# A change to a kernel

A Trainium2 kernel in raw Bass. Each change is traced through the code before it is run; then its result is given, and at the end why.

## The inputs

From the reference program:

~~~python
kernel_name = 'mk_adj_resnorm_d2_adj_r2_2f37e4'
_drawn_inputs = setup_inputs
def setup_inputs(seed: int=0):
    np.random.seed(seed)
    _w = jnp.asarray
    def _rec_inputs():
        import jax
        import jax.numpy as jnp
        _gk = jax.random.key(seed)
        x = -0.001003 + 1 * jax.random.normal(jax.random.fold_in(_gk, 1), (6144, 128), jnp.float32)
        _w = (1.0 + jnp.arange(6144, dtype=jnp.float32)) ** (-0.5)
        _w = _w / _w.mean()
        _pij = jnp.clip(0.000325521 * _w[:, None] * _w[None, :], 0.0, 1.0)
        _a = jax.random.uniform(jax.random.fold_in(_gk, 2), (6144, 6144)) < _pij
        adj = _a.astype(jnp.int32)
        return (x, adj)
    x, adj = _rec_inputs()
    def _L0_gnn_setup():
        import jax, jax.numpy as jnp
        import numpy as np
        M = 6144
        N = 6144
        D = 128
        TEMPERATURE = 0.07
        NEG_PAD = jnp.float32(-2 ** 32 + 1)
        key = jax.random.key(seed)
        k1, k2, k3, k4 = jax.random.split(key, 4)
        xx_anchor = jax.random.normal(k1, (M, D), dtype=jnp.float32)
        inp = jax.random.normal(k2, (N, D), dtype=jnp.float32)
        adj = (jax.random.uniform(k3, (M, N)) < 0.002).astype(jnp.int32)
        limit = jnp.sqrt(6.0 / (D + D)).astype(jnp.float32)
        weight = jax.random.uniform(k4, (D, D), minval=-limit, maxval=limit, dtype=jnp.float32)
        return {'xx_anchor': xx_anchor, 'input': inp, 'adj': adj, 'weight': weight}
    _L0_gnn_all = _L0_gnn_setup()
    _L0_gnn_in = {k: v for k, v in _L0_gnn_all.items() if k in ('input', 'weight')}
    del _L0_gnn_all
    def _L1_gnn_setup():
        import jax, jax.numpy as jnp
        import numpy as np
        NEG_INF = -9000000000000000.0
        LEAKY_SLOPE = 0.01
        key = jax.random.key(seed)
        k1, k2, k3, k4 = jax.random.split(key, 4)
        N, F = (4096, 128)
        inp = jax.random.normal(k1, (N, F), dtype=jnp.float32)
        adj = jax.random.randint(k2, (N, N), 0, 2, dtype=jnp.int32)
        gain = 1.414
        limW = gain * np.sqrt(6.0 / (F + F))
        W = jax.random.uniform(k3, (F, F), minval=-limW, maxval=limW, dtype=jnp.float32)
        lima = gain * np.sqrt(6.0 / (2 * F + 1))
        a = jax.random.uniform(k4, (2 * F, 1), minval=-lima, maxval=lima, dtype=jnp.float32)
        return {'input': inp, 'adj': adj, 'W': W, 'a': a}
    _L1_gnn_all = _L1_gnn_setup()
    _L1_gnn_in = {k: v for k, v in _L1_gnn_all.items() if k in ('W', 'a')}
    del _L1_gnn_all
    return {'x': x, 'adj': adj, 'L0_gnn_input': _L0_gnn_in['input'], 'L0_gnn_weight': _L0_gnn_in['weight'], 'L1_gnn_W': _L1_gnn_in['W'], 'L1_gnn_a': _L1_gnn_in['a']}
def setup_inputs(seed=0):
    import zlib
    import numpy as np
    out = dict(_drawn_inputs(seed))
    spreads = {}
    factors = {}
    for name, (base, spread) in spreads.items():
        noise = np.random.default_rng([zlib.crc32(name.encode()), seed]).standard_normal(out[name].shape)
        drawn = base * np.exp(spread * noise) if base else spread * noise
        out[name] = jnp.asarray(drawn.astype(out[name].dtype))
    for name, factor in factors.items():
        out[name] = (out[name] * factor).astype(out[name].dtype)
    return out
~~~

## The kernel

This version passes the check below. Parts that the changes do not touch are left out, as marked.

~~~python
from contextlib import ExitStack, contextmanager
import concourse.bass as bass
from concourse import mybir
P = 128
U = 3
W = 2 * U
SUB = 3
G = SUB * P
PIECES = 12
AHEAD = 3
RING = 3
V_STAGES = ((0, 1), (1, 2), (2, 4), (4, 7), (7, 9))
A_STAGES = ((9, 10), (10, 11), (11, 12))
V_PIECES = V_STAGES[-1][-1]
A_PIECES = PIECES - V_PIECES
TEMPERATURE = 0.07
SLOPE = 0.01
EPS = 1e-5
BIG = 2.0 ** 60
LEAST = -3.0e38
ALU = mybir.AluOpType
ACT = mybir.ActivationFunctionType
AX = mybir.AxisListType
# ... lines 24 to 27 left out
def graph_attention_kernel(nc, x, xT, adjT, feat, w0, w1, w1T, a, x1_dram, table, masks, out):
    N, D = feat.shape
    NG = N // G
    C = N // P
    PC = C // PIECES
    PER_RING = V_PIECES // RING
    TURNS = C // U
    DEN = D
    COLT, COLTS = D + 1, D + 2
    LATE = 2
    HW = D + 3
    ROWT = D + 3
    WX = D + 4
    PADROW = NG * N
    LOC = C + 2
# ... lines 43 to 48 left out
    with ExitStack() as ctx:
        def sb(name, shape, dt=F32):
            return ctx.enter_context(nc.sbuf_tensor(name, shape, dt))
        def pb(name, shape, dt=F32):
            return ctx.enter_context(nc.psum_tensor(name, shape, dt))
        def sem(name):
            return ctx.enter_context(nc.semaphore(name))
        ident = sb("ident", [P, P])
        before = sb("before", [P, P])
        shift = sb("shift", [P, P])
        steps = sb("steps", [P, P])
        ones = sb("ones", [P, P])
        mask_w = sb("mask_w", [P, P], BF16)
        zrow = sb("zrow", [1, 512], BF16)
# ... lines 63 to 98 left out
        V = sb("V", [P, C * HW])
        F = sb("F", [P, C * G], BF16)
        S = sb("S", [P, C * G])
# ... lines 102 to 105 left out
        M = sb("M", [P, G])
        mcol = sb("mcol", [P, SUB])
        mrow_t = sb("mrow_t", [P, SUB])
        rterm = sb("rterm", [P, 2, SUB])
        diag = sb("diag", [P, SUB, P])
        xT_sb = sb("xT_sb", [P, 2 * G])
# ... lines 112 to 120 left out
        mvs = sb("mvs", [P, NG * SUB, 2])
        rstd = sb("rstd", [P, NG * SUB])
        var = sb("var", [P, NG * SUB])
        half = sb("half", [P, NG * SUB], I32)
        rsq = sb("rsq", [P, NG * SUB])
        shifts = sb("shifts", [P, NG * SUB])
        xn = sb("xn", [P, SUB, D])
        xsum = sb("xsum", [P, NG])
        xmean = sb("xmean", [P, 1])
        hrow = sb("hrow", [P, SUB, HW])
        s1col = sb("s1col", [P, NG * SUB])
        ps_T = pb("ps_T", [P, U, P])
        ps_S = pb("ps_S", [P, U, 512])
        ps_O = pb("ps_O", [P, SUB, D + 1])
        ps_B = pb("ps_B", [P, G])
        ps_L = pb("ps_L", [P, 512])
        ps_X = pb("ps_X", [P, 512])
        s_load = sem("s_load")
        s_feat = sem("s_feat")
        s_ones = sem("s_ones")
        s_const = sem("s_const")
        s_vconst = sem("s_vconst")
        s_wx = sem("s_wx")
        s_w1x = sem("s_w1x")
        s_mean = sem("s_mean")
        s_meanc = sem("s_meanc")
        s_xmean = sem("s_xmean")
        s_scan = [sem(f"s_scan{b}") for b in range(RING)]
        s_piece_v = sem("s_piece_v")
        s_scan_a = sem("s_scan_a")
        s_occ_a = sem("s_occ_a")
        s_occ_free = sem("s_occ_free")
        s_tot = sem("s_tot")
        s_off = sem("s_off")
        s_bound = sem("s_bound")
        s_reach = sem("s_reach")
        s_pick = sem("s_pick")
        s_list = sem("s_list")
        s_small = sem("s_small")
        s_small_free = sem("s_small_free")
        s_apart = sem("s_apart")
        s_idx = sem("s_idx")
        s_gf = [sem(f"s_gf{u}") for u in range(U)]
        s_gm = [sem(f"s_gm{u}") for u in range(U)]
        s_feed = sem("s_feed")
        s_kst = sem("s_kst")
        s_tr = sem("s_tr")
        s_kt = sem("s_kt")
        s_fill = sem("s_fill")
        s_mst = sem("s_mst")
        s_raw = sem("s_raw")
        s_sc = sem("s_sc")
        s_max = sem("s_max")
        s_mT = sem("s_mT")
        s_diag = sem("s_diag")
        s_mb = sem("s_mb")
        s_dif = sem("s_dif")
        s_p = sem("s_p")
        s_pv = sem("s_pv")
        s_pre = sem("s_pre")
        s_q = sem("s_q")
        s_O = sem("s_O")
        s_O_free = sem("s_O_free")
        s_xn = sem("s_xn")
        s_xT = sem("s_xT")
        s_xTc = sem("s_xTc")
        s_h = sem("s_h")
        s_hc = sem("s_hc")
        s_st = sem("s_st")
        s_rstd = sem("s_rstd")
        s_norm = sem("s_norm")
        s_out = sem("s_out")
        feat_all = S[:, 0:C * D]
        xnT = qT
        diag_flat = xn
        y_all = scan_buf[:, :, :, :].rearrange("p b c i -> p (b c i)")[:, 0:NG * G].bitcast(F32)
        block = ctx.enter_context(nc.Block())
        def rounds(eng, layer, g):
            at = layer * (NG + 1)
            lo = eng.value_load(bounds[0:1, bass.ds(g + at, 1)], min_val=0, max_val=2 * NG * TURNS)
            hi = eng.value_load(bounds[0:1, bass.ds(g + at + 1, 1)], min_val=1, max_val=2 * NG * TURNS)
            return lo, hi
        @contextmanager
        def steps_of(eng, g):
            turn = eng.value_load(bounds[0:1, bass.ds(g, 1)], min_val=0, max_val=NG * TURNS)
            at = 2 * (NG + 1)
            lo = eng.value_load(bounds[0:1, bass.ds(g + at, 1)], min_val=0, max_val=NG * TURNS)
            hi = eng.value_load(bounds[0:1, bass.ds(g + at + 1, 1)], min_val=1, max_val=NG * TURNS)
            with eng.Fori(lo, hi) as j:
                yield j, nc.s_assert_within(
                    turn + (j - lo) * (W // U), 0, NG * TURNS - 1,
                    skip_runtime_bounds_check_because="a group has at most TURNS turns, TURNS even")
        def ring(eng, k):
            return eng.snap((k % TURNS) * U)
        def listed(eng, k, end=None):
            at = k if end is None else (k * -1) + (end - 1)
            return eng.snap(nc.s_assert_within(
                at, 0, NG * TURNS - 1, skip_runtime_bounds_check_because="a group has at most TURNS turns"))
        def backwards(eng, g):
            return eng.snap(nc.s_assert_within((g * -1) + (NG - 1), 0, NG - 1,
                                               skip_runtime_bounds_check_because="g runs to NG"))
        def apart(eng):
            eng.sem_inc(s_apart, 1)
        @block.sync
        def _(sp):
            def scan(g):
                for n in range(V_PIECES):
                    sp.wait_ge(s_piece_v, g * V_PIECES + n + 1)
                    sp.dma_start(scan_buf[:, n % RING, :, :],
                                 scan_src[bass.ds(g, 1), :, n * PC:(n + 1) * PC, :].rearrange("g p c i -> (g p) c i")
                                 ).then_inc(s_scan[n % RING], 16)
            def small(layer, g):
                if layer == 1:
                    sp.wait_ge(s_small, 32 * NG + 16 * g)
                elif not isinstance(g, int) or g > 0:
                    sp.wait_ge(s_small, 32 * g)
                apart(sp)
                sp.wait_ge(s_small_free, g + layer * NG + 1)
                apart(sp)
                at = bass.ds((g % 2) * G, G)
                if layer == 0:
                    sp.dma_start(xT_sb[:, at], xT_groups[bass.ds(g, 1), :, :].rearrange("g d i -> (g d) i")
                                 ).then_inc(s_small, 16)
                rows, group = (x_rows, g) if layer == 0 else (x1_rows, backwards(sp, g))
                sp.dma_start(xres[:, at].rearrange("p (s d) -> p s d", s=SUB),
                             rows[bass.ds(group, 1), :, :, :].rearrange("g p s d -> (g p) s d")).then_inc(s_small, 16)
# ... lines 247 to 274 left out
        def _(pool):
            nc.gpsimd.memset(ones[:, :], 1.0).then_inc(s_ones, 1)
            nc.gpsimd.memset(onesC[:, :], 1.0)
            nc.gpsimd.memset(big[:, :], BIG)
            nc.gpsimd.memset(zrow[:, :], 0.0)
            nc.gpsimd.memset(hrow[:, :, DEN:DEN + 1], 1.0)
            nc.gpsimd.iota(iota_s[:, :], [[1, U * P]], base=0, channel_multiplier=0, allow_small_or_imprecise_dtypes=True)
            nc.gpsimd.iota(iota_turn[:, :], [[P * U, TURNS]], base=0, channel_multiplier=0,
                           allow_small_or_imprecise_dtypes=True)
            nc.gpsimd.iota(place_i[:, :], [[P, W]], base=0, channel_multiplier=1)
            nc.gpsimd.memset(group_row[:, :], float(-PADROW))
            nc.gpsimd.memset(V[:, :].rearrange("p (r w) -> p r w", w=HW)[:, :, DEN:DEN + 1], 1.0)
            pool.wait_ge(s_ones, 1)
            for target, base, op in ((ident, 0, ALU.is_equal), (before, 0, ALU.is_gt), (shift, -1, ALU.is_equal)):
                nc.gpsimd.affine_select(out=target[:, :], in_=ones[:, :], pattern=[[1, P]], compare_op=op,
                                        fill=0.0, base=base, channel_multiplier=-1)
            nc.gpsimd.affine_select(out=local[:, C:C + 1], in_=ones[:, 0:1], pattern=[[0, 1]], compare_op=ALU.is_gt,
                                    fill=0.0, base=0, channel_multiplier=1).then_inc(s_const, 1)
            def fetch(layer, k, end=None):
                at = listed(pool, k, end)
                for u in range(U):
# ... lines 296 to 301 left out
                    pool.indirect_dma_start(
                        out=st_feat[:, u, 0:(D if layer == 0 else HW)], out_offset=None,
                        in_=(feat if layer == 0 else table),
                        in_offset=bass.IndirectOffsetOnAxis(idx[:, u, 0:1].bitcast(U32), 0)).then_inc(s_gf[u], 16)
                    if layer == 0:
                        pool.indirect_dma_start(
                            out=st_mask[:, u, :], out_offset=None, in_=adjT,
                            in_offset=bass.IndirectOffsetOnAxis(idx[:, u, 1:2].bitcast(U32), 0)).then_inc(s_gm[u], 16)
            def feed(layer, k):
                slot = ring(pool, k)
                w = D if layer == 0 else HW
                for u in range(U):
                    pool.wait_ge(s_pv, k * U + u + 1)
                    pool.wait_ge(s_gf[u], 16 * k + 16)
                    apart(pool)
                    last = nc.gpsimd.tensor_copy(V[:, bass.ds((slot + u) * HW, w)], st_feat[:, u, 0:w])
                    if layer == 0:
                        pool.wait_ge(s_gm[u], 16 * k + 16)
                        apart(pool)
                        last = nc.gpsimd.tensor_copy(F[:, bass.ds((slot + u) * G, G)], st_mask[:, u, :])
                    last.then_inc(s_feed, 1)
            pool.sem_inc(s_feed, U)
# ... lines 324 to 337 left out
        def _(act):
            act.sem_inc(s_mst, 16)
            act.sem_inc(s_st, 32)
            def load_piece(g, n):
                act.dma_start(scan_buf[:, RING, :, :],
                              scan_src[bass.ds(g, 1), :, n * PC:(n + 1) * PC, :].rearrange("g p c i -> (g p) c i")
                              ).then_inc(s_scan_a, 16)
            load_piece(0, V_PIECES)
            def weights():
                act.wait_ge(s_wx, 1)
                nc.scalar.copy(w1x[:, COLT:COLT + 1], ps_X[:, 1:2])
                nc.scalar.mul(w1x[:, COLTS:COLTS + 1], ps_X[:, 1:2], SLOPE)
                nc.scalar.copy(w1x[:, ROWT:ROWT + 1], ps_X[:, 0:1]).then_inc(s_w1x, 1)
                act.wait_ge(s_mean, 1)
                nc.scalar.mul(mean0[:, :], ps_X[:, 0:D], 1.0 / N).then_inc(s_meanc, 1)
            def scan(g, stage, load_next=True):
                if stage == 0:
                    act.wait_ge(s_occ_free, g + 1)
# ... lines 356 to 364 left out
                        apart(act)
                        if n < PIECES - 1:
                            load_piece(g, n + 1)
                        else:
                            load_piece(g + 1, V_PIECES)
            def exponentials(lo, hi, scale):
                with act.Fori(lo, hi) as k:
                    slot = ring(act, k)
                    act.wait_ge(s_dif, k + 2)
                    for u in range(U):
                        act.wait_ge(s_pv, k * U + u + 1 + C - U)
                        nc.scalar.activation(prob[:, u, :], S[:, bass.ds((slot + u) * G, G)], ACT.Exp,
                                             scale=scale).then_inc(s_p, 1)
            def scores(g):
                act.wait_ge(s_list, g + 1)
                apart(act)
                lo, hi = rounds(act, 0, g)
                act.wait_ge(s_pre, g + 1)
                nc.scalar.copy(qT[:, :], ps_B[:, :]).then_inc(s_q, 1)
                with act.Fori(lo, hi) as k:
                    slot = ring(act, k)
                    at = listed(act, k)
                    act.wait_ge(s_feed, k * U + 2 * U)
                    nc.scalar.copy(kst[:, :, :],
                                   V[:, bass.ds(slot * HW, U * HW)].rearrange("p (u w) -> p u w", u=U)[:, :, 0:D]
                                   ).then_inc(s_kst, 1)
                    act.wait_ge(s_tr, k + 1)
                    nc.scalar.copy(kT[:, :, :], ps_T[:, :, :]).then_inc(s_kt, 1)
                    act.wait_ge(s_mst, 16 * k + 16)
                    nc.scalar.activation(fill[:, :, :], F[:, bass.ds(slot * G, U * G)].rearrange("p (u i) -> p u i", u=U),
                                         ACT.Relu, scale=-BIG, bias=big[:, 0:1]).then_inc(s_fill, 1)
                    act.wait_ge(s_fill, k + 1)
                    act.dma_start(masks[bass.ds(at, 1), :, :, :].rearrange("t p u i -> (t p) u i"),
                                  fill[:, :, :]).then_inc(s_mst, 16)
                    for u in range(U):
                        act.wait_ge(s_raw, k * U + u + 1)
                        nc.scalar.copy(S[:, bass.ds((slot + u) * G, G)], ps_S[:, u, 0:G]).then_inc(s_sc, 1)
            def new_rows(g):
                act.wait_ge(s_xT, g + 1)
                nc.scalar.activation(xnT[:, :], ps_X[:, 0:G], ACT.Copy,
                                     accum_out=xsum[:, bass.ds(g, 1)]).then_inc(s_xTc, 1)
                act.wait_ge(s_h, g + 1)
                act.wait_ge(s_st, 32 * g + 32)
                hx = ps_X[:, 0:SUB * WX].rearrange("p (s w) -> p s w", s=SUB)
                nc.scalar.copy(hrow[:, :, 0:D], hx[:, :, 0:D])
                nc.scalar.copy(hrow[:, :, COLT:HW], hx[:, :, COLT:HW])
                nc.scalar.copy(s1col[:, bass.ds(g * SUB, SUB)], hx[:, :, ROWT:WX].rearrange("p s o -> p (s o)")
                               ).then_inc(s_hc, 1)
                act.wait_ge(s_hc, g + 1)
                act.dma_start(table_rows[bass.ds(g, 1), :, :, :].rearrange("g p s d -> (g p) s d"),
                              hrow[:, :, :]).then_inc(s_st, 16)
                act.dma_start(x1_rows[bass.ds(g, 1), :, :, :].rearrange("g p s d -> (g p) s d"),
                              xn[:, :, :]).then_inc(s_st, 16)
            def attend1(g):
                lo, hi = rounds(act, 1, g)
                act.wait_ge(s_mb, NG + g + 1)
                with act.Fori(lo, hi) as k:
                    slot = ring(act, k)
                    for u in range(U):
                        nc.scalar.activation(S[:, bass.ds((slot + u) * G, G)], ps_S[:, 0, 0:G], ACT.Identity,
                                             bias=V[:, bass.ds((slot + u) * HW + COLTS, 1)]).then_inc(s_sc, 1)
                exponentials(lo, hi, 1.0)
            def attend0(g, scans, scores_next, last=False):
                if scans:
                    scan(g + AHEAD, 0)
                exponentials(*rounds(act, 0, g), 1.0 / TEMPERATURE)
                if scans:
                    scan(g + AHEAD, 1)
                if scores_next:
                    scores(g + 1)
                if scans:
                    scan(g + AHEAD, 2, load_next=not last)
                new_rows(g)
            for g in range(AHEAD):
                if g == AHEAD - 1:
                    weights()
                    scores(0)
                for stage in range(len(A_STAGES)):
                    scan(g, stage)
            with act.Fori(0, NG - AHEAD - 1) as g:
                attend0(g, True, True)
            attend0(NG - AHEAD - 1, True, True, last=True)
            with act.Fori(NG - AHEAD, NG - 1) as g:
                attend0(g, False, True)
            attend0(NG - 1, False, False)
            act.wait_ge(s_mean, 2)
            nc.scalar.copy(mean1[:, :], ps_X[:, 0:D]).then_inc(s_meanc, 1)
            def store_output(g):
                act.dma_start(out_rows[NG - 1 - g], y_all[:, g * G:(g + 1) * G].rearrange("p (s d) -> p s d", s=SUB)
                              ).then_inc(s_out, 16)
            with act.Fori(0, NG - 1) as g:
                attend1(g)
            act.wait_ge(s_rstd, 1)
            for g in range(NG - LATE):
                for n in range(g * SUB, (g + 1) * SUB):
                    rows = y_all[:, n * D:(n + 1) * D]
                    last = nc.scalar.activation(rows, rows, ACT.Identity, scale=rstd[:, n:n + 1], bias=shifts[:, n:n + 1])
                last.then_inc(s_norm, 1)
                act.wait_ge(s_norm, g + 1)
                store_output(g)
            attend1(NG - 1)
            for g in range(NG - LATE, NG):
                act.wait_ge(s_xn, g + LATE + 1)
                store_output(g)
            act.wait_ge(s_out, 16 * NG)
        @block.tensor
        def _(pe):
            pe.sem_inc(s_pv, C)
            pe.wait_ge(s_const, 1)
            def compact(g):
                pe.wait_ge(s_tot, g + 1)
                count = prefix[:, C - 1:C]
                nc.tensor.matmul(ps_L[:, 0:C], steps[:, :], prefix[:, :], start=True, stop=True)
                nc.tensor.matmul(ps_L[:, C:C + 1], shift[:, :], count, start=True, stop=True)
                nc.tensor.matmul(ps_L[:, C + 1:C + 2], before[:, :], count, start=True, stop=True)
                nc.tensor.matmul(ps_L[:, C + 2:C + 3], ones[:, :], count, start=True, stop=True).then_inc(s_off, 1)
                pe.wait_ge(s_bound, g + 1)
                apart(pe)
                with steps_of(pe, g) as (j, _):
                    pe.wait_ge(s_reach, j + 1)
                    for u in range(W):
                        last = nc.tensor.matmul(ps_L[:, 64 * (u + 1):64 * (u + 1) + LOC],
                                                reached[:, u * P:(u + 1) * P], local[:, :], start=True, stop=True)
                    last.then_inc(s_pick, 1)
            def transpose_maximum(gg):
                pe.wait_ge(s_max, gg + 1)
                for s in range(SUB):
                    last = nc.tensor.transpose(ps_B[:, s * P:(s + 1) * P], M[:, s * P:(s + 1) * P], ident[:, :])
                last.then_inc(s_mT, 1)
            def zero_sums(gg):
                pe.wait_ge(s_O_free, gg + 1)
                nc.tensor.matmul(ps_O[:, :, :].rearrange("p s d -> p (s d)"), zrow[:, 0:P], zrow[:, 0:SUB * (D + 1)],
                                 start=True, stop=False, skip_group_check=True)
            def broadcast(layer, gg):
                pe.wait_ge(s_diag, gg + 1)
                if layer == 1:
                    nc.tensor.matmul(ps_S[:, 0, 0:G], ones[:, :], diag_flat[:, :, :].rearrange("p s i -> p (s i)"),
                                     start=True, stop=True)
                nc.tensor.matmul(ps_B[:, :], ones[:, :], diag[:, :, :].rearrange("p s i -> p (s i)"),
                                 start=True, stop=True).then_inc(s_mb, 1)
            def sums(lo, hi):
                with pe.Fori(lo, hi) as k:
                    slot = ring(pe, k)
                    for u in range(U):
                        pe.wait_ge(s_p, k * U + u + 1)
                        for s in range(SUB):
                            last = nc.tensor.matmul(ps_O[:, s, :], prob[:, u, s * P:(s + 1) * P],
                                                    V[:, bass.ds((slot + u) * HW, D + 1)], start=False, stop=False,
                                                    skip_group_check=True)
                        last.then_inc(s_pv, 1)
                nc.tensor.matmul(ps_O[:, :, :].rearrange("p s d -> p (s d)"), zrow[:, 0:P], zrow[:, 0:SUB * (D + 1)],
                                 start=False, stop=True, skip_group_check=True).then_inc(s_O, 1)
            def scores(g):
                lo, hi = rounds(pe, 0, g)
                pe.wait_ge(s_dif, lo + 1)
                pe.wait_ge(s_small, 32 * g + 32)
                nc.tensor.matmul(ps_B[:, :], w0_sb[:, :], xT_sb[:, bass.ds((g % 2) * G, G)],
                                 start=True, stop=True).then_inc(s_pre, 1)
                pe.wait_ge(s_q, g + 1)
                apart(pe)
                with pe.Fori(lo, hi) as k:
                    pe.wait_ge(s_kst, k + 1)
                    for u in range(U):
                        last = nc.tensor.transpose(ps_T[:, u, :], kst[:, u, :], ident[:, :])
                    last.then_inc(s_tr, 1)
                    pe.wait_ge(s_kt, k + 1)
                    for u in range(U):
                        nc.tensor.matmul(ps_S[:, u, 0:G], kT[:, u, :], qT[:, :], start=True, stop=False)
                        if u == 0:
                            pe.wait_ge(s_fill, k + 1)
                        nc.tensor.matmul(ps_S[:, u, 0:G], mask_w[:, :], fill[:, u, :], start=False, stop=True
                                         ).then_inc(s_raw, 1)
            def new_rows(g):
                pe.wait_ge(s_xn, g + 1)
                for s in range(SUB):
                    last = nc.tensor.transpose(ps_X[:, s * P:(s + 1) * P], xn[:, s, :], ident[:, :])
                last.then_inc(s_xT, 1)
                pe.wait_ge(s_xTc, g + 1)
                for s in range(SUB):
                    last = nc.tensor.matmul(ps_X[:, s * WX:(s + 1) * WX], xnT[:, s * P:(s + 1) * P], w1x[:, :],
                                            start=(s == 0), stop=True, skip_group_check=True)
                last.then_inc(s_h, 1)
            def attend0(g, compacts, scores_next):
                zero_sums(g)
                broadcast(0, g)
                sums(*rounds(pe, 0, g))
                if scores_next:
                    scores(g + 1)
                if scores_next:
                    transpose_maximum(g + 1)
                if compacts:
                    compact(g + AHEAD)
                new_rows(g)
            def attend1(g):
                transpose_maximum(g + NG)
                broadcast(1, g + NG)
                zero_sums(g + NG)
                sums(*rounds(pe, 1, g))
# ... lines 563 to 565 left out
            pe.wait_ge(s_load, 64)
            nc.tensor.matmul(ps_X[:, 0:2], w1T_sb[:, :], a_sb[:, :], start=True, stop=True).then_inc(s_wx, 1)
            pe.wait_ge(s_w1x, 1)
            pe.wait_ge(s_feat, 16)
            for c in range(C):
                last = nc.tensor.matmul(ps_X[:, 0:D], ones[:, :], feat_all[:, c * D:(c + 1) * D],
                                        start=(c == 0), stop=(c == C - 1))
            last.then_inc(s_mean, 1)
# ... lines 574 to 577 left out
            with pe.Fori(0, NG - AHEAD) as g:
                attend0(g, True, True)
            with pe.Fori(NG - AHEAD, NG - 1) as g:
                attend0(g, False, True)
            attend0(NG - 1, False, False)
            pe.wait_ge(s_hc, NG)
            pe.wait_ge(s_xmean, 1)
            nc.tensor.matmul(ps_X[:, 0:D], diag[:, 0, :], w1x[:, 0:D], start=True, stop=True).then_inc(s_mean, 1)
            with pe.Fori(0, NG) as g:
                attend1(g)
        @block.vector
        def _(dve):
# ... lines 590 to 600 left out
            def scan(g, stage):
                for n in range(*V_STAGES[stage]):
                    dve.wait_ge(s_scan[n % RING], (g * PER_RING + n // RING) * 16 + 16)
                    nc.vector.tensor_reduce(occ[:, n * PC:(n + 1) * PC], scan_buf[:, n % RING, :, :],
                                            AX.X, ALU.max).then_inc(s_piece_v, 1)
            def compact(g, scans=True):
                dve.drain()
                dve.wait_ge(s_occ_a, g * A_PIECES + A_PIECES)
# ... lines 609 to 628 left out
                nc.vector.scalar_tensor_tensor(out=turn_sum[:, :], in0=turn_n[:, :], scalar=1.0,
                                               in1=turn_sum[:, :], op0=ALU.max, op1=ALU.add)
                dve.drain()
                nc.vector.tensor_copy(bounds[0:1, bass.ds(g + 1, 1)], turn_sum[:, 0:1])
# ... lines 633 to 668 left out
            def rsqrt(n):
# ... lines 670 to 673 left out
                                        ALU.mult, ALU.add)
                for _ in range(3):
                    dve.drain()
                    nc.vector.tensor_tensor(rsq[:, 0:n], rstd[:, 0:n], rstd[:, 0:n], ALU.mult)
                    dve.drain()
                    nc.vector.scalar_tensor_tensor(out=rsq[:, 0:n], in0=rsq[:, 0:n], scalar=-0.5, in1=var[:, 0:n],
                                                   op0=ALU.mult, op1=ALU.mult)
                    dve.drain()
                    nc.vector.scalar_tensor_tensor(out=rstd[:, 0:n], in0=rsq[:, 0:n], scalar=1.5, in1=rstd[:, 0:n],
                                                   op0=ALU.add, op1=ALU.mult)
                dve.drain()
            def diagonal(target, col):
                return nc.vector.tensor_tensor(target[:, :, :], ident[:, :].unsqueeze(1).to_broadcast([P, SUB, P]),
                                               col.unsqueeze(2).to_broadcast([P, SUB, P]), ALU.mult)
            def attended(layer, g, target):
                dve.wait_ge(s_O, g + layer * NG + 1)
                nc.vector.tensor_scalar(rden[:, :], ps_O[:, :, DEN:DEN + 1].rearrange("p s o -> p (s o)"), 0.5, None,
                                        ALU.max)
                dve.drain()
                nc.vector.reciprocal(rden[:, :], rden[:, :])
                dve.drain()
                nc.vector.tensor_tensor(rdf[:, :], rden[:, :], full[:, bass.ds((g % 2) * SUB, SUB)], ALU.mult)
                dve.drain()
                if layer == 0:
                    dve.wait_ge(s_small, 32 * g + 32)
                else:
                    dve.wait_ge(s_small, 32 * NG + 16 * g + 16)
                    dve.wait_ge(s_meanc, 2)
                for s in range(SUB):
                    last = nc.vector.scalar_tensor_tensor(out=y[:, s, :], in0=ps_O[:, s, 0:D], scalar=rdf[:, s:s + 1],
                                                          in1=xres[:, bass.ds((g % 2) * G + s * D, D)],
                                                          op0=ALU.mult, op1=ALU.add)
                last.then_inc(s_small_free, 1)
                dve.drain()
                for s in range(SUB):
                    last = nc.vector.scalar_tensor_tensor(out=target(s), in0=(mean0 if layer == 0 else mean1)[:, :],
                                                          scalar=empty[:, bass.ds((g % 2) * SUB + s, 1)], in1=y[:, s, :],
                                                          op0=ALU.mult, op1=ALU.add)
                last.then_inc(s_O_free, 1)
                dve.drain()
                for s in range(SUB):
                    nc.vector.bn_stats(stats[:, s, :], target(s))
                dve.drain()
                for s in range(SUB):
                    nc.vector.bn_aggr(mv[:, s, :], stats[:, s, :])
                dve.drain()
            def maximum_ready():
                dve.drain()
                nc.vector.tensor_copy(mcol[:, 0:1], M[:, 0:1]).then_inc(s_max, 1)
            def row_maximum(layer, g):
                dve.wait_ge(s_mT, g + layer * NG + 1)
                nc.vector.tensor_reduce(mcol[:, :], ps_B[:, :].rearrange("p (s q) -> p s q", s=SUB), AX.X,
                                        ALU.max if layer == 0 else ALU.min)
                dve.drain()
            def greatest_scores(g):
                lo, hi = rounds(dve, 0, g)
                nc.vector.memset(M[:, :], LEAST)
                with dve.Fori(lo, hi) as k:
                    slot = ring(dve, k)
                    for u in range(U):
                        dve.drain()
                        dve.wait_ge(s_sc, k * U + u + 1)
                        nc.vector.tensor_tensor(M[:, :], M[:, :], S[:, bass.ds((slot + u) * G, G)], ALU.max)
                maximum_ready()
            def attend0(g, scans, scores_next, final=False):
                row_maximum(0, g)
                diagonal(diag, mcol[:, :]).then_inc(s_diag, 1)
                nc.vector.tensor_scalar(empty[:, bass.ds((g % 2) * SUB, SUB)], mcol[:, :], -BIG / 2, None, ALU.is_lt)
                nc.vector.tensor_scalar(full[:, bass.ds((g % 2) * SUB, SUB)], mcol[:, :], -BIG / 2, None, ALU.is_ge)
                if scans:
                    scan(g + AHEAD, 2)
                lo, hi = rounds(dve, 0, g)
                dve.wait_ge(s_mb, g + 1)
                apart(dve)
                with dve.Fori(lo, hi) as k:
                    turn = S[:, bass.ds(ring(dve, k) * G, U * G)].rearrange("p (u i) -> p u i", u=U)
                    nc.vector.tensor_tensor(turn, turn, ps_B[:, :].unsqueeze(1).to_broadcast([P, U, G]), ALU.subtract
                                            ).then_inc(s_dif, 1)
                if scans:
                    scan(g + AHEAD, 3)
                attended(0, g, lambda s: y[:, s, :])
                nc.vector.tensor_scalar(var[:, 0:SUB], mv[:, :, 1:2].rearrange("p s o -> p (s o)"), EPS, None, ALU.add)
                rsqrt(SUB)
                dve.wait_ge(s_st, 32 * g + 32)
                for s in range(SUB):
                    last = nc.vector.tensor_scalar(xn[:, s, :], y[:, s, :], mv[:, s, 0:1], rstd[:, s:s + 1],
                                                   ALU.subtract, ALU.mult)
                last.then_inc(s_xn, 1)
                if scans:
                    scan(g + AHEAD, 4)
                if scores_next:
                    greatest_scores(g + 1)
                if scans:
                    compact(g + AHEAD, not final)
            def greatest_terms(g):
                lo, hi = rounds(dve, 1, g)
                nc.vector.memset(M[:, :], -LEAST)
                with dve.Fori(lo, hi) as k:
                    slot = ring(dve, k)
                    for u in range(U):
                        dve.drain()
                        if u == 0:
                            dve.wait_ge(s_mst, k * 16 + 32)
                            dve.wait_ge(s_feed, k * U + 2 * U)
                        nc.vector.scalar_tensor_tensor(out=M[:, :], in0=F[:, bass.ds((slot + u) * G, G)],
                                                       scalar=V[:, bass.ds((slot + u) * HW + COLT, 1)],
                                                       in1=M[:, :], op0=ALU.subtract, op1=ALU.min)
                maximum_ready()
            def row_terms(g):
                mine = bass.ds((g % 2) * SUB, SUB)
                row_maximum(1, g)
                s1 = s1col[:, bass.ds(backwards(dve, g) * SUB, SUB)]
                nc.vector.tensor_tensor(mrow_t[:, :], s1, mcol[:, :], ALU.subtract)
                nc.vector.tensor_scalar(empty[:, mine], mcol[:, :], BIG / 2, None, ALU.is_gt)
                nc.vector.tensor_scalar(full[:, mine], mcol[:, :], BIG / 2, None, ALU.is_le)
                dve.drain()
                nc.vector.scalar_tensor_tensor(out=mrow_t[:, :], in0=mrow_t[:, :], scalar=SLOPE, in1=mrow_t[:, :],
                                               op0=ALU.mult, op1=ALU.max)
                dve.drain()
                nc.vector.tensor_tensor(rterm[:, 0, :], s1, mrow_t[:, :], ALU.subtract)
                nc.vector.scalar_tensor_tensor(out=rterm[:, 1, :], in0=s1, scalar=SLOPE, in1=mrow_t[:, :],
                                               op0=ALU.mult, op1=ALU.subtract)
                dve.drain()
                diagonal(diag_flat, rterm[:, 1, :])
                diagonal(diag, rterm[:, 0, :]).then_inc(s_diag, 1)
            def exponents1(g):
                lo, hi = rounds(dve, 1, g)
                dve.wait_ge(s_mb, g + NG + 1)
                apart(dve)
                with dve.Fori(lo, hi) as k:
                    slot = ring(dve, k)
                    for u in range(U):
                        dve.wait_ge(s_sc, k * U + u + 1)
                        at = bass.ds((slot + u) * G, G)
                        nc.vector.scalar_tensor_tensor(out=S[:, at], in0=ps_B[:, :],
                                                       scalar=V[:, bass.ds((slot + u) * HW + COLT, 1)],
                                                       in1=S[:, at], op0=ALU.add, op1=ALU.max)
                    dve.drain()
                    turn = bass.ds(slot * G, U * G)
                    nc.vector.tensor_tensor(S[:, turn], S[:, turn], F[:, turn], ALU.subtract).then_inc(s_dif, 1)
            def new_rows1(g):
                attended(1, g, lambda s: y_all[:, bass.ds(g * G + s * D, D)])
                nc.vector.tensor_copy(mvs[:, bass.ds(g * SUB, SUB), :], mv[:, :, :])
            nc.vector.tensor_copy(place0[:, :], place_i[:, :])
            dve.drain()
            for g in range(AHEAD):
                for stage in range(0 if g == 0 else 2, len(V_STAGES)):
                    scan(g, stage)
                if g == AHEAD - 1:
                    greatest_scores(0)
                compact(g)
            with dve.Fori(0, NG - AHEAD - 1) as g:
                attend0(g, True, True)
            attend0(NG - AHEAD - 1, True, True, final=True)
            with dve.Fori(NG - AHEAD, NG - 1) as g:
                attend0(g, False, True)
            nc.vector.tensor_scalar(bounds[0:1, NG + 1:2 * NG + 2], bounds[0:1, NG + 1:2 * NG + 2], turn_sum[0:1, 0:1],
                                    turn_sum[0:1, 0:1], ALU.add, ALU.add)
            attend0(NG - 1, False, False)
            dve.wait_ge(s_xTc, NG)
            nc.vector.tensor_reduce(xmean[:, :], xsum[:, :], AX.X, ALU.add)
            dve.drain()
            nc.vector.tensor_scalar(diag[:, 0, :], ones[:, :], xmean[:, 0:1], 1.0 / N, ALU.mult, ALU.mult
                                    ).then_inc(s_xmean, 1)
            dve.wait_ge(s_meanc, 2)
            greatest_terms(0)
            row_terms(0)
            exponents1(0)
            def middle(g):
                greatest_terms(g)
                row_terms(g)
                new_rows1(g - 1)
                exponents1(g)
            def rstds(first, count):
                dve.drain()
                nc.vector.tensor_scalar(var[:, 0:count], mvs[:, first:first + count, 1:2].rearrange("p s o -> p (s o)"),
                                        EPS, None, ALU.add)
                rsqrt(count)
            with dve.Fori(1, NG - 1) as g:
# ... lines 853 to 868 left out
def kernel(**inputs):
# ... lines 870 to 888 left out
    args = [nc.dram_tensor(f"in_{k}", v.shape, mb.dt.from_np(v.dtype), kind="ExternalInput").ap()
            for k, v in arrays.items()]
    x1_dram = nc.dram_tensor("x1_dram", (n, d), F32, kind="Internal").ap()
    table = nc.dram_tensor("table", (n, d + 3), F32, kind="Internal").ap()
    masks = nc.dram_tensor("masks", (n // G * (n // P // U), P, U, G), BF16, kind="Internal").ap()
    out = nc.dram_tensor("out_x", (n, d), F32, kind="ExternalOutput").ap()
# ... lines 895 to 898 left out
~~~

## The check

Each version is built for the chip and then run in the instruction-level simulator with its race detector on. The run must end, and the outputs must be finite and agree with the reference within bounds. A version can fail by a data race, a semaphore race, a deadlock, NaN or inf, wrong values, a read of memory that it has not written, or a refusal by the build. The simulator fills memory that was never written with NaN and refuses most reads of bytes that still belong to an earlier tile.

## Change 1, to the kernel above

~~~diff
--- before.py
+++ after.py
@@ -173,6 +173,8 @@
         s_max = sem("s_max")
         s_mT = sem("s_mT")
         s_diag = sem("s_diag")
+        s_diag_flat = sem("s_diag_flat")
+        s_flat = sem("s_flat")
         s_mb = sem("s_mb")
         s_dif = sem("s_dif")
         s_p = sem("s_p")
@@ -417,7 +419,7 @@
                               xn[:, :, :]).then_inc(s_st, 16)
             def attend1(g):
                 lo, hi = rounds(act, 1, g)
-                act.wait_ge(s_mb, NG + g + 1)
+                act.wait_ge(s_flat, g + 1)
                 with act.Fori(lo, hi) as k:
                     slot = ring(act, k)
                     for u in range(U):
@@ -496,10 +498,11 @@
                 nc.tensor.matmul(ps_O[:, :, :].rearrange("p s d -> p (s d)"), zrow[:, 0:P], zrow[:, 0:SUB * (D + 1)],
                                  start=True, stop=False, skip_group_check=True)
             def broadcast(layer, gg):
+                if layer == 1:
+                    pe.wait_ge(s_diag_flat, gg - NG + 1)
+                    nc.tensor.matmul(ps_S[:, 0, 0:G], ones[:, :], diag_flat[:, :, :].rearrange("p s i -> p (s i)"),
+                                     start=True, stop=True).then_inc(s_flat, 1)
                 pe.wait_ge(s_diag, gg + 1)
-                if layer == 1:
-                    nc.tensor.matmul(ps_S[:, 0, 0:G], ones[:, :], diag_flat[:, :, :].rearrange("p s i -> p (s i)"),
-                                     start=True, stop=True)
                 nc.tensor.matmul(ps_B[:, :], ones[:, :], diag[:, :, :].rearrange("p s i -> p (s i)"),
                                  start=True, stop=True).then_inc(s_mb, 1)
             def sums(lo, hi):
@@ -726,14 +729,19 @@
                                         ALU.max if layer == 0 else ALU.min)
                 dve.drain()
             def greatest_scores(g):
+                pair = y[:, :, :].rearrange("p s d -> p (s d)")
                 lo, hi = rounds(dve, 0, g)
+                dve.drain()
                 nc.vector.memset(M[:, :], LEAST)
                 with dve.Fori(lo, hi) as k:
                     slot = ring(dve, k)
-                    for u in range(U):
-                        dve.drain()
-                        dve.wait_ge(s_sc, k * U + u + 1)
-                        nc.vector.tensor_tensor(M[:, :], M[:, :], S[:, bass.ds((slot + u) * G, G)], ALU.max)
+                    dve.wait_ge(s_sc, k * U + 2)
+                    nc.vector.tensor_tensor(pair, S[:, bass.ds(slot * G, G)], S[:, bass.ds((slot + 1) * G, G)], ALU.max)
+                    dve.drain()
+                    nc.vector.tensor_tensor(M[:, :], M[:, :], pair, ALU.max)
+                    dve.drain()
+                    dve.wait_ge(s_sc, k * U + 3)
+                    nc.vector.tensor_tensor(M[:, :], M[:, :], S[:, bass.ds((slot + 2) * G, G)], ALU.max)
                 maximum_ready()
             def attend0(g, scans, scores_next, final=False):
                 row_maximum(0, g)
@@ -794,7 +802,7 @@
                 nc.vector.scalar_tensor_tensor(out=rterm[:, 1, :], in0=s1, scalar=SLOPE, in1=mrow_t[:, :],
                                                op0=ALU.mult, op1=ALU.subtract)
                 dve.drain()
-                diagonal(diag_flat, rterm[:, 1, :])
+                diagonal(diag_flat, rterm[:, 1, :]).then_inc(s_diag_flat, 1)
                 diagonal(diag, rterm[:, 0, :]).then_inc(s_diag, 1)
             def exponents1(g):
                 lo, hi = rounds(dve, 1, g)
~~~

### Trace

1. Hunks in order.
- H1: new semaphores `s_diag_flat`, `s_flat`.
- H2: ACT `attend1` waits `s_flat >= g+1` instead of `s_mb >= NG+g+1`; touches reads of `ps_S[:,0]`, `V`, writes of `S`.
- H3: PE `broadcast` layer 1: the `ps_S[:,0]` matmul moves before the `s_diag` wait, waits `s_diag_flat`, increments `s_flat`.
- H4: DVE `greatest_scores`: new view `pair` of `y`, a `dve.drain()` before the memset, three max ops per turn with two drains; touches `y`, `M`, `S`, `s_sc`.
- H5: DVE `row_terms`: `diagonal(diag_flat, ...)` increments `s_diag_flat`.

2. Constants. N=6144, G=384, NG=16, C=48, TURNS=16, U=3, D=128. Two more semaphores is small against the 256 on the core, of which some are reserved.

3. Counts of the new semaphores. `row_terms(g)` runs once per layer-1 group, so `s_diag_flat` reaches g+1. PE calls `broadcast(1, g + NG)` and waits `gg - NG + 1` = g+1: 1 at g=0, 8 at g=7, 16 at g=15. `s_flat` gets one increment per group; ACT waits g+1 in the `Fori(0, NG-1)` and 16 in `attend1(NG - 1)`. The lines that call `row_terms` for g≥1 are partly left out. Each semaphore has one incrementing engine, in order. Can increment g+2 of `s_diag_flat` overtake the PE wait for g+1? `row_terms(g+1)` waits `s_mT`, which PE raises after `broadcast(g)`. The next `s_flat` increment follows `sums(g)`, which waits `s_p` from ACT's `attend1(g)`. Both are ordered; no cycle is added, since the waits only move earlier.

4. H3, read of `diag_flat`. The increment sits on the writing instruction, so the matmul reads finished data. Next write of `diag_flat` in `row_terms(g+1)` follows `s_mT` from a later transpose, and MATMULs complete in program order per the Trainium skill's TensorE page. Overwrite of `ps_S[:,0]` against ACT's reads of group g-1: PE has passed `sums(g-1)`, whose `s_p` waits follow those ACT reads through `s_sc` and `s_dif`. This order is intact.

5. H2, what ACT loses. The old `s_mb` implied completion of `diagonal(diag)`; the new wait implies completion of `diagonal(diag_flat)`, one DVE instruction earlier. ACT in `attend1` reads `ps_S` bank 0, `V[COLTS]`, writes `S`. It touches neither `diag` nor `ps_B`. `V` feed is ordered through DVE's `s_feed` wait in `greatest_terms`, drains, and `s_diag_flat`. Earlier uses of `S` (exp reads, DVE subtract of group g-1) precede `s_p`, then `sums(g-1)`, then the `s_flat` matmul. ACT may now read `ps_S` while PE writes `ps_B`: `ps_S` is [P,3,512] fp32, three whole 2 KiB banks, so the access is in a different bank. `exponents1` still waits both `s_mb` and `s_sc`. H2 holds.

6. H4, shape and first write. `y` is declared in lines left out; its use `y[:, s, :]` against `ps_O[:, s, 0:D]` gives SUB×D = 384 = G, matching `M` [P,G]. `pair` is fully written by the first op of each turn before `M = max(M, pair)` reads it, with a drain between. All operands are SBUF, starting at partition 0, legal for DVE.

7. H4, waits. With lo=0: k=0 waits `s_sc>=2` for slots 0,1, then `>=3` for slot 2. k=5: slot 15, waits 17, 18. k=15: slot 45, waits 47, 48, reads columns up to 48·384 = C·G. ACT increments `s_sc` once per u in order, so k·3+2 covers u=0,1. Max of the three is unchanged in value.

8. H4, clobbering `y`. In `attend0`, `greatest_scores(g+1)` follows the `xn` writes, `tensor_scalar(xn[:, s, :], y[:, s, :], ...)`, the last readers of `y`. The new `dve.drain()` at the top of `greatest_scores` completes them before `pair` is written. The next `attended` rewrites all of `y` from `ps_O`, after `maximum_ready`'s drain. No other engine touches `y` in the printed lines. No stale value survives.

9. H4, same-engine order inside the loop. Name the ops A (`pair` write), B (`M=max(M,pair)`), Cc (`M=max(M,S2)`). Sequence: memset M, A, drain, B, drain, Cc, A', drain, B', drain, Cc', then `maximum_ready` drain.
- memset M to B: a drain lies between.
- A to B on `pair`: drained.
- B to Cc on `M`: drained.
- Cc to A': Cc reads and writes `M`, reads `S`; A' writes `pair`, reads `S`. Shared bytes are reads only of different `S` slots.
- B reads `pair`, A' overwrites it: the drain after B lies between.
- Cc to B' on `M`: the drain after A' covers it.
- last Cc to the `tensor_copy` of `M[:,0:1]`: `maximum_ready` drains.
The removed block carried three drains and three `s_sc` waits; the wait for k·3+1 is subsumed by k·3+2. Every dependent pair has a drain.

10. The memset of `M` against PE's earlier `transpose_maximum` read: `row_maximum` waited `s_mT` earlier in `attend0`; unchanged in position.

11. H5 neighbours. `diagonal(diag_flat)` and `diagonal(diag)` both read `ident` and `rterm`, after a drain; each carries one increment. `diag_flat = xn`: the layer-0 DMA of `xn` (`s_st`) against this write is unchanged by the diff. PE `ps_B` matmul still waits `s_diag`, which follows `row_maximum`'s read of `ps_B`.

12. One more lost order: the first `attend1(0)` on ACT writes `S` slots and reads `ps_S` after layer 0. ACT's own layer-0 reads of `ps_S` finished before `s_sc`, consumed by DVE and reaching PE via `s_max`. DVE's layer-0 reads of `S` precede the drains before `s_diag_flat`. Covered.

13. Weighing. No fault follows from the printed lines. The riskiest new accesses are the `pair` write into `y`, closed by the added `dve.drain()` at the top of `greatest_scores` and the drain after B, and ACT's earlier read of `ps_S[:,0]`, closed by `.then_inc(s_flat, 1)` on the writing matmul. The version is expected to pass; a data race through lines left out is the residual risk.

Verdict before the run: it passes the check (chance of passing: 85 in 100).

### Result

The version passed the check.

## Why change 1 passed

A near version failed with a data race:

~~~text
RaceCondition: Single-core race (core 0)
WRITE(y) without proper synchronization with prior op READ(y) which is DVE instruction #227, but this WRITE is only synchronized with DVE instructions through #226.
Prior Instruction I-3481 : DVE TensorScalarPtr wait:S[s_st]>=R[DVE_tmp_3407] out=[dt.float32@xn_set:[[384, 128], [1, 128]]] in=[dt.float32@y_set:[[384, 128], [1, 128]], dt.float32@mv_set:[[6, 128], [1, 1]], dt.float32@rstd_set:[[48, 128], [1, 1]]] op0=AluOpType.subtract reverse0=False op1=AluOpType.mult reverse1=False apply_transpose=False is_tensor_scalar_addr=False is_scalar_tensor_tensor=False is_tensor_tensor_scan=False negate_second_output=False 
[cut]
~~~

From that version to this one:

~~~diff
--- before.py
+++ after.py
@@ -732,4 +732,5 @@
                 pair = y[:, :, :].rearrange("p s d -> p (s d)")
                 lo, hi = rounds(dve, 0, g)
+                dve.drain()
                 nc.vector.memset(M[:, :], LEAST)
                 with dve.Fori(lo, hi) as k:
~~~

The tightest spot is the reuse of `y` as `pair`. In `attend0` the three `tensor_scalar(xn[:, s, :], y[:, s, :], ...)` ops read `y`, and `greatest_scores(g + 1)` then overwrites all 384 columns through `pair`. Between them stand `scan(g + AHEAD, 4)`, the memset and the `s_sc` wait, none of which waits on those reads. The added `dve.drain()` before `memset(M[:, :], LEAST)` does.

The near version lacks it and fails: `WRITE(y)` against `READ(y)` by I-3481, with `out` `xn_set`, inputs `y_set`, `mv_set`, `rstd_set` and a wait on `s_st`, which fits the first `xn` op. The write is synchronized only through #226, likely by the last drain of `rsqrt`. The message is cut before it names the writer; in that version the only write of `y` between those reads and the next drain is the `pair` max.

The rule comes from the message: program order on DVE does not order a write after an earlier read. The Trainium skill's page "VectorE: DVE Perf Modes" measures the read-after-write case only; harm on a chip is not run. In the original kernel the next write of `y` was in `attended`, behind its own drains.

The new semaphores hold because `s_diag_flat` and `s_flat` sit on the writing instructions.

The trace in hindsight. Step 8 decided it: it named the `xn` ops as the last readers of `y` and the new drain as the closing line, the read the near version's message names. Step 6 inferred the shape of `y` from its use, since the declaration is left out; `y_set:[[384, 128], ...]` confirms 384 per partition. Step 3 rested on the left-out loop after `Fori(1, NG - 1)`. Step 11 closed the `xn` store against the `diag_flat` write on "unchanged by the diff" without tracing it. The pass settles these doubts and step 13's residual race for the simulator's run only.

To carry over. When a change borrows an existing SBUF buffer as scratch on DVE, find that buffer's last readers, those on the same engine included, and check that a semaphore wait that covers those reads, or for DVE's own reads a drain, stands between them and the first new write.
